# A change to a kernel

A Trainium2 kernel in Tile for eight cores. Each change is traced through the code before it is run; then its result is given, and at the end why.

## The inputs

From the reference program:

~~~python
kernel_name = 'mk_decoder_preln_d1_seqx_r4_526f86'
~~~

The reference program's inputs, by name, type and shape, before any split over the cores:

~~~text
x: bfloat16 [4, 512, 512]
ctx_2048: bfloat16 [4, 512, 512]
L0_attn_Wq: bfloat16 [512, 512]
L0_attn_Wk: bfloat16 [128, 512]
L0_attn_Wv: bfloat16 [128, 512]
L0_attn_Wo: bfloat16 [512, 512]
L0_ffn_w_gate: bfloat16 [2048, 512]
L0_ffn_w_up: bfloat16 [2048, 512]
L0_ffn_w_down: bfloat16 [512, 2048]
~~~

## The kernel

This version passes the check below.

~~~python
import numpy as np
from concourse import bass, mybir
from concourse.masks import make_identity
BF = mybir.dt.bfloat16
F32 = mybir.dt.float32
I8 = mybir.dt.int8
ACT = mybir.ActivationFunctionType
ALU = mybir.AluOpType
AX = mybir.AxisListType
GROUPS = [list(range(8))]
NEG = -1e30
MAGIC = 12582912.0
EPS = 1e-5
def input_shard_spec():
    c8 = ("core_a", "core_b", "hbm")
    return {
        "x": (("core_a", "core_b"), None, None),
        "ctx_2048": (("core_a", "core_b"), None, None),
        "L0_ffn_w_gate": (c8, None),
        "L0_ffn_w_up": (c8, None),
        "L0_ffn_w_down": (None, c8),
    }
def kernel(tc, ins, outs):
    nc = tc.nc
    out = outs[0]
    V, S, G, T_ = nc.vector, nc.scalar, nc.gpsimd, nc.tensor
    from contextlib import ExitStack
    with ExitStack() as es:
        cp = es.enter_context(tc.sbuf_pool(name="const", bufs=1))
        wk = es.enter_context(tc.sbuf_pool(name="work", bufs=2))
        w1 = es.enter_context(tc.sbuf_pool(name="work1", bufs=1))
        pp = es.enter_context(tc.sbuf_pool(name="probs", bufs=3))
        ps_x = es.enter_context(tc.psum_pool(name="ps_x", bufs=2))
        ps_s = es.enter_context(tc.psum_pool(name="ps_s", bufs=2))
        ps_o = es.enter_context(tc.psum_pool(name="ps_o", bufs=1))
        ps_m = es.enter_context(tc.psum_pool(name="ps_m", bufs=1))
        xn = cp.tile([128, 4, 512], BF, name="xn")
        for t in range(4):
            (nc.sync if t % 2 == 0 else nc.scalar).dma_start(
                out=xn[:, t], in_=ins["x"][0, t * 128:(t + 1) * 128, :])
        wnat = {}
        for n, q in (("L0_attn_Wq", nc.sync), ("L0_attn_Wk", nc.scalar), ("L0_attn_Wv", nc.scalar)):
            o = ins[n].shape[0]
            wnat[n] = cp.tile([128, o // 128, 512], BF, name=n)
            q.dma_start(out=wnat[n][:], in_=ins[n][:, :].rearrange("(t p) i -> p t i", p=128))
        fw = cp.tile([128, 3, 1024], BF, name="fw")
        nc.scalar.dma_start(out=fw[:, 0].rearrange("p (t i) -> p t i", t=2),
                            in_=ins["L0_ffn_w_gate"][:, :].rearrange("(t p) i -> p t i", p=128))
        nc.sync.dma_start(out=fw[:, 1].rearrange("p (t i) -> p t i", t=2),
                          in_=ins["L0_ffn_w_up"][:, :].rearrange("(t p) i -> p t i", p=128))
        nc.scalar.dma_start(out=fw[:, 2].rearrange("p (t i) -> p t i", t=4),
                            in_=ins["L0_ffn_w_down"][:, :].rearrange("(t p) i -> p t i", p=128))
        wo = cp.tile([128, 4, 512], BF, name="wo")
        nc.sync.dma_start(out=wo[:], in_=ins["L0_attn_Wo"][:, :].rearrange("(t p) i -> p t i", p=128))
        pid = nc.partition_id()
        par = pid % 2
        xo = cp.tile([128, 2, 512], BF, name="xo")
        co = cp.tile([128, 2, 512], BF, name="co")
        for dst, src in ((xo, ins["x"]), (co, ins["ctx_2048"])):
            v = src[0, :, :].rearrange("(t s w p) f -> s w p t f", t=2, s=2, w=2)
            for s in range(2):
                nc.sync.dma_start(out=dst[64 * s:64 * s + 64, :, :], in_=v[s, bass.ds(par, 1)])
        ident = cp.tile([128, 128], BF, name="ident")
        make_identity(nc, ident[:])
        ones = cp.tile([128, 128], F32, name="ones")
        G.memset(ones[:], 1.0)
        nhalf = cp.tile([128, 4], F32, name="nhalf")
        G.memset(nhalf[:], -0.5)
        ones_b = cp.tile([128, 128], BF, name="ones_b")
        G.memset(ones_b[:], 1.0)
        sel = cp.tile([128, 2, 4, 64], BF, name="sel")
        G.memset(sel[:], 0.0)
        big = cp.tile([128, 2, 192], BF, name="big")
        G.memset(big[:], 0.0)
        for i in range(4):
            v = sel[32 * i:32 * i + 32]
            G.affine_select(out=v, in_=v, compare_op=ALU.not_equal, fill=1.0, base=0,
                            pattern=[[-32, 2], [0, 4], [1, 64]], channel_multiplier=-1)
            v = big[32 * i:32 * i + 32]
            G.affine_select(out=v, in_=v, compare_op=ALU.is_ge, fill=NEG, base=64,
                            pattern=[[32, 2], [-1, 192]], channel_multiplier=1)
        mk = cp.tile([128, 2, 128], BF, name="mk")
        G.tensor_copy(mk[:], big[:, :, bass.ds(64 - par * 64, 128)])
        e16 = cp.tile([1, 4, 32], BF, name="e16")
        G.memset(e16[:], 0.0)
        G.memset(e16[:, :, 16:17], 1.0)
        onerow = cp.tile([1, 512], BF, name="onerow")
        G.memset(onerow[:], 1.0)
        mxh = [cp.tile([128, 2, 2, 2, 4, 32], BF, name="mxh%d" % T) for T in range(2)]
        for T in range(2):
            G.memset(mxh[T][:], 0.0)
        wqT = cp.tile([128, 4, 4, 8, 32], BF, name="wqT")
        V.memset(wqT[:], 0.0)
        wkT = cp.tile([128, 4, 8, 32], BF, name="wkT")
        V.memset(wkT[:], 0.0)
        vp = cp.tile([128, 4, 8, 17], BF, name="vp")
        G.memset(vp[:], 1.0)
        vT = cp.tile([128, 2, 4, 2, 65], BF, name="vT")
        G.memset(vT[:], 1.0)
        def layernorm_stats(src, n, tag):
            st = wk.tile([128, n, 6], F32, name="st" + tag)
            mv = wk.tile([128, n, 2], F32, name="mv" + tag)
            rs = wk.tile([128, n], F32, name="rs" + tag)
            for t in range(n):
                V.bn_stats(st[:, t], src(t))
                V.bn_aggr(mv[:, t], st[:, t])
            G.tensor_scalar(rs[:], mv[:, :, 1], EPS, None, ALU.add)
            G.tensor_tensor(rs[:], rs[:], nhalf[:, 0:n], ALU.pow)
            return mv, rs
        xl = cp.tile([128, 4, 512], BF, name="xl")
        xlT = cp.tile([128, 4, 512], BF, name="xlT")
        for t in range(4):
            mv, rs = layernorm_stats(lambda _: xn[:, t], 1, "a")
            V.tensor_scalar(xl[:, t], xn[:, t], mv[:, 0, 0:1], rs[:, 0:1], ALU.subtract, ALU.mult)
            pt = ps_x.tile([128, 4, 128], BF, name="x")
            for k in range(4):
                T_.transpose(pt[:, k], xl[:, t, k * 128:(k + 1) * 128], ident[:])
            V.tensor_copy(xlT[:, :, t * 128:(t + 1) * 128], pt[:])
        for k in range(4):
            pt = ps_x.tile([128, 4, 128], BF, name="x")
            for ob in range(4):
                T_.transpose(pt[:, ob], wnat["L0_attn_Wq"][:, ob, k * 128:(k + 1) * 128], ident[:])
            S.copy(wqT[:, k, :, :, 0:16].rearrange("p j g d -> p g j d"),
                          pt[:].rearrange("p b (g j d) -> p (b g) j d", g=2, j=4))
        pt = ps_x.tile([128, 4, 128], BF, name="x")
        for k in range(4):
            T_.transpose(pt[:, k], wnat["L0_attn_Wk"][:, 0, k * 128:(k + 1) * 128], ident[:])
        S.copy(wkT[:, :, :, 0:16], pt[:].rearrange("p k (g d) -> p k g d", d=16))
        wvT = cp.tile([128, 4, 128], BF, name="wvT")
        pt = ps_x.tile([128, 4, 128], BF, name="x")
        for k in range(4):
            T_.transpose(pt[:, k], wnat["L0_attn_Wv"][:, 0, k * 128:(k + 1) * 128], ident[:])
        S.copy(wvT[:], pt[:])
        qT = [cp.tile([128, 4, 4, 64], BF, name="qT%d" % s) for s in range(2)]
        kT = [cp.tile([128, 512], BF, name="kT%d" % s) for s in range(2)]
        own = xlT[:].rearrange("p k (t w q) -> p k t w q", t=4, w=2)
        for s in range(2):
            pm = ps_m.tile([128, 512], F32, name="mm")
            for k in range(4):
                T_.matmul(pm[:], wkT[:, k, 4 * s:4 * s + 4, :], xlT[:, k, :], start=(k == 0), stop=False)
            T_.matmul(pm[:], e16[:].rearrange("p c d -> p (c d)"), onerow[:], start=False, stop=True)
            S.copy(kT[s][:], pm[:])
            for jp in range(2):
                pm = ps_x.tile([128, 2, 4, 64], F32, name="x")
                for jj in range(2):
                    for k in range(4):
                        T_.matmul(pm[:, jj], wqT[:, k, 2 * jp + jj, 4 * s:4 * s + 4, :], own[:, k, :, bass.ds(par, 1), :],
                                  start=(k == 0), stop=(k == 3))
                (V.tensor_copy if jp else S.copy)(qT[s][:, :, 2 * jp:2 * jp + 2, :].rearrange("p t j q -> p j t q"), pm[:])
        pm = ps_m.tile([128, 4, 128], F32, name="mm")
        for t in range(4):
            for k in range(4):
                T_.matmul(pm[:, t], xlT[:, k, t * 128:(t + 1) * 128], wvT[:, k], start=(k == 0), stop=(k == 3))
        S.copy(vp[:, :, :, 0:16], pm[:].rearrange("p t (g d) -> p t g d", d=16))
        woT = cp.tile([128, 4, 512], BF, name="woT")
        for k in range(4):
            pt = ps_x.tile([128, 4, 128], BF, name="x")
            for ob in range(4):
                T_.transpose(pt[:, ob], wo[:, ob, k * 128:(k + 1) * 128], ident[:])
            S.copy(woT[:, k].rearrange("p (b o) -> p b o", b=4), pt[:])
        for T in range(2):
            pt = ps_x.tile([128, 4, 128], BF, name="x")
            for nb in range(4):
                T_.transpose(pt[:, nb], co[:, T, nb * 128:(nb + 1) * 128], ident[:])
            S.copy(vT[:, T, :, :, 0:64], pt[:].rearrange("p n (h c) -> p n h c", h=2))
        def max_pass(T, s):
            for t2 in range(2):
                t = 2 * T + t2
                W = (t + 1) * 128
                npk = 2 if t < 2 else 1
                for jp0 in range(0, 2, npk):
                    for c in range(4):
                        r = slice(32 * c, 32 * c + 32)
                        st = ps_x.tile([128, npk, W], F32, name="x")
                        for i in range(npk):
                            T_.matmul(st[:, i], qT[s][r, t, 2 * (jp0 + i):2 * (jp0 + i) + 2, :], kT[s][r, 0:W],
                                      start=True, stop=False)
                            for rb in range(2):
                                T_.matmul(st[:, i, W - 128:W], sel[r, rb, 0:2, :], mk[r, rb, :],
                                          start=False, stop=(rb == 1))
                        V.tensor_reduce(mxh[T][:, s, t2, jp0:jp0 + npk, c, 16], st[:], axis=AX.X, op=ALU.max, negate=True)
            q2 = wk.tile([128, 2, 4, 64], BF, name="q2_%d" % s)
            pt = ps_m.tile([128, 4, 128], BF, name="mm")
            for t2 in range(2):
                for jp in range(2):
                    T_.transpose(pt[:, t2 * 2 + jp], mxh[T][:, s, t2, jp].rearrange("p c d -> p (c d)"), ident[:])
            V.tensor_tensor(q2[:].rearrange("p t j q -> p (t j q)"), pt[:].rearrange("p a b -> p (a b)"),
                            qT[s][:, 2 * T:2 * T + 2].rearrange("p t j q -> p (t j q)"), ALU.add)
            return q2
        def exp_pass(T, s, q2, on):
            ot = ps_o.tile([128, 4, 4, 17], F32, name="o")
            first = True
            for c in range(4):
                g = 4 * s + c
                r = slice(32 * c, 32 * c + 32)
                prs = []
                for k0 in range(0, 2 * T + 2, 2):
                    st = ps_s.tile([128, 1024], F32, name="s")
                    pr = pp.tile([128, 1024], BF, name="p")
                    diag = k0 == 2 * T
                    q = q2[r].rearrange("p t j q -> p j t q")
                    T_.matmul(st[:, 0:512], kT[s][r, k0 * 128:(k0 + 1) * 128], q, start=True, stop=not diag)
                    if diag:
                        for rb in range(2):
                            T_.matmul(st[:, 0:512].rearrange("p (j t q) -> p j t q", j=4, t=2)[:, :, 0, :],
                                      mk[r, rb, :], sel[r, rb], start=False, stop=(rb == 1))
                        T_.matmul(st[:, 512:768], kT[s][r, (k0 + 1) * 128:(k0 + 2) * 128], q2[r, 1], start=True, stop=False)
                        for rb in range(2):
                            T_.matmul(st[:, 512:768], mk[r, rb, :], sel[r, rb], start=False, stop=(rb == 1))
                    else:
                        T_.matmul(st[:, 512:1024], kT[s][r, (k0 + 1) * 128:(k0 + 2) * 128], q, start=True, stop=True)
                    n = 768 if diag else 1024
                    S.activation(pr[:, 0:n], st[:, 0:n], ACT.Exp, scale=0.25)
                    prs.append(pr)
                for j in range(4):
                    for kt in range(2 * T + 1):
                        p0 = (kt % 2) * 512 + j * 128
                        T_.matmul(ot[:, c, j, :], prs[kt // 2][:, p0:p0 + 128], vp[:, kt, g, :],
                                  start=first, stop=False, skip_group_check=True)
                        first = False
                for j in range(4):
                    p0 = 512 + j * 64
                    T_.matmul(ot[64:128, c, j, :], prs[-1][:, p0:p0 + 64], vp[:, 2 * T + 1, g, :],
                              start=False, stop=True, skip_group_check=True)
            ov = ot[:].rearrange("p c j d -> p (c j) d")
            rr = wk.tile([128, 16], F32, name="rr")
            V.reciprocal(rr[:], ov[:, :, 16])
            V.tensor_tensor(on[:, s * 256:(s + 1) * 256].rearrange("p (a d) -> p a d", d=16), ov[:, :, 0:16],
                            rr[:].unsqueeze(2).to_broadcast([128, 16, 16]), ALU.mult)
        def attn_out(T, on):
            pt = ps_m.tile([128, 4, 128], BF, name="mm")
            for k in range(4):
                T_.transpose(pt[:, k], on[:, k * 128:(k + 1) * 128], ident[:])
            oT = wk.tile([128, 4, 128], BF, name="oT")
            S.copy(oT[:], pt[:])
            pm = ps_m.tile([128, 512], F32, name="mm")
            for k in range(4):
                T_.matmul(pm[:], oT[:, k], woT[:, k], start=(k == 0), stop=(k == 3))
            x2 = wk.tile([128, 512], F32, name="x2")
            V.tensor_tensor(x2[:], pm[:], xo[:, T], ALU.add)
            mv, rs = layernorm_stats(lambda _: x2[:], 1, "b")
            qx = wk.tile([128, 512], BF, name="qx")
            V.tensor_scalar(qx[:], x2[:], mv[:, 0, 0:1], rs[:, 0:1], ALU.subtract, ALU.mult)
            return x2, qx
        x3 = cp.tile([128, 2, 512], F32, name="x3")
        def xattn(T, x2, qx):
            rn = wk.tile([128, 4, 2, 64], BF, name="rn")
            dgs = []
            for hh in range(2):
                r = slice(64 * hh, 64 * hh + 64)
                nm = wk.tile([128, 4], F32, name="nm")
                dg = wk.tile([128, 4, 128], BF, name="dg")
                for mb in range(4):
                    st = ps_x.tile([128, 512], F32, name="x")
                    T_.matmul(st[:], qx[r, mb * 128:(mb + 1) * 128], co[r, T, :], start=True, stop=True)
                    V.tensor_reduce(nm[:, mb:mb + 1], st[:], axis=AX.X, op=ALU.max, negate=True)
                    G.tensor_scalar(dg[:, mb], ident[:], nm[:, mb:mb + 1], None, ALU.mult)
                dgs.append(dg)
            for hh in range(2):
                r = slice(64 * hh, 64 * hh + 64)
                dg = dgs[hh]
                prs = []
                for half in range(2):
                    st = ps_s.tile([128, 1024], F32, name="s")
                    pr = pp.tile([128, 1024], BF, name="p")
                    for n2 in range(2):
                        nb = 2 * half + n2
                        T_.matmul(st[:, n2 * 512:(n2 + 1) * 512], co[r, T, nb * 128:(nb + 1) * 128], qx[r, :],
                                  start=True, stop=False)
                    for n2 in range(2):
                        T_.matmul(st[:, n2 * 512:(n2 + 1) * 512], ones_b[:], dg[:], start=False, stop=True)
                    S.activation(pr[:], st[:], ACT.Exp, scale=0.125)
                    prs.append(pr)
                ot = ps_o.tile([128, 4, 65], F32, name="o")
                for mb in range(4):
                    for nb in range(4):
                        p0 = (nb % 2) * 512 + mb * 128
                        T_.matmul(ot[:, mb], prs[nb // 2][:, p0:p0 + 128], vT[:, T, nb, hh],
                                  start=(nb == 0), stop=(nb == 3))
                rx = wk.tile([128, 4], F32, name="rx")
                V.reciprocal(rx[:], ot[:, :, 64])
                V.tensor_tensor(rn[:, :, hh], ot[:, :, 0:64], rx[:].unsqueeze(2).to_broadcast([128, 4, 64]), ALU.mult)
            pt = ps_m.tile([128, 4, 128], BF, name="mm")
            for mb in range(4):
                T_.transpose(pt[:, mb], rn[:, mb].rearrange("p h c -> p (h c)"), ident[:])
            V.tensor_tensor(x3[:, T], x2[:], pt[:].rearrange("p a b -> p (a b)"), ALU.add)
        on0 = wk.tile([128, 512], BF, name="on")
        q2a = [max_pass(0, s) for s in range(2)]
        for s in range(2):
            exp_pass(0, s, q2a[s], on0)
        x20, qx0 = attn_out(0, on0)
        q2b0 = max_pass(1, 0)
        fwT = cp.tile([128, 3, 1024], BF, name="fwT")
        asum = cp.tile([128, 4], F32, name="asum")
        G.memset(asum[:], 0.0)
        junk = w1.tile([128, 1024], BF, name="junk")
        for m in range(3):
            S.activation(junk[:], fw[:, m], ACT.Abs, accum_out=asum[:, m:m + 1])
        pm = ps_m.tile([128, 4], F32, name="mm")
        T_.matmul(pm[:], ones[:], asum[:], start=True, stop=True)
        tot = cp.tile([128, 4], F32, name="tot")
        V.tensor_copy(tot[:], pm[:])
        tot_all = cp.tile([128, 8, 4], F32, name="tot_all")
        with tc.collective(replica_groups=GROUPS, shared_outs=[tot_all[:]], sems=1, stream="tot") as cc:
            (recv,) = cc.sems
            inc = cc.remote_dma_broadcast_einops(tot_all[:], tot[:], remote_sem=recv, repeat="R p f -> S p R f")
            cc.wait_inc(recv, inc, acquire=[tot_all[:]])
        wsc = cp.tile([128, 4], F32, name="wsc")
        V.tensor_reduce(wsc[:], tot_all[:].rearrange("p r f -> p f r"), axis=AX.X, op=ALU.add)
        V.tensor_scalar(wsc[:], wsc[:], 1.0 / 1048576.0, EPS, ALU.mult, ALU.add)
        thr = cp.tile([128, 2, 4], F32, name="thr")
        V.tensor_scalar(thr[:, 0], wsc[:], 0.5, None, ALU.mult)
        V.tensor_scalar(thr[:, 1], wsc[:], -0.5, None, ALU.mult)
        wq_all = cp.tile([128, 3, 8, 1024], BF, name="wq_all")
        wq_mine = cp.tile([128, 3, 1024], BF, name="wq_mine")
        for m in range(3):
            if m < 2:
                pt = ps_m.tile([128, 4, 2, 128], BF, name="mm")
                for k in range(4):
                    for ob in range(2):
                        T_.transpose(pt[:, k, ob], fw[:, m, ob * 512 + k * 128:ob * 512 + (k + 1) * 128], ident[:])
            else:
                pt = ps_m.tile([128, 2, 4, 128], BF, name="mm")
                for ii in range(2):
                    for ob in range(4):
                        T_.transpose(pt[:, ii, ob], fw[:, m, ob * 256 + ii * 128:ob * 256 + (ii + 1) * 128], ident[:])
            S.copy(fwT[:, m], pt[:].rearrange("p a b c -> p (a b c)"))
        for m in range(3):
            neg = w1.tile([128, 1024], BF, name="neg")
            V.tensor_scalar(neg[:], fwT[:, m], thr[:, 1, m:m + 1], None, ALU.is_lt)
            V.scalar_tensor_tensor(wq_mine[:, m], fwT[:, m], thr[:, 0, m:m + 1], neg[:], ALU.is_gt, ALU.subtract)
            with tc.collective(replica_groups=GROUPS, shared_outs=[wq_all[:, m]], sems=1, stream="w%d" % m) as cc:
                (recv,) = cc.sems
                inc = cc.remote_dma_broadcast_einops(wq_all[:, m], wq_mine[:, m], remote_sem=recv,
                                                     repeat="R p f -> S p R f")
                cc.wait_inc(recv, inc, acquire=[wq_all[:, m]])
        xattn(0, x20, qx0)
        q2b1 = max_pass(1, 1)
        on1 = wk.tile([128, 512], BF, name="on")
        exp_pass(1, 0, q2b0, on1)
        exp_pass(1, 1, q2b1, on1)
        x21, qx1 = attn_out(1, on1)
        xattn(1, x21, qx1)
        for T in range(2):
            mv, rs = layernorm_stats(lambda _: x3[:, T], 1, "c")
            xl3 = wk.tile([128, 512], F32, name="xl3")
            V.tensor_scalar(xl3[:], x3[:, T], mv[:, 0, 0:1], rs[:, 0:1], ALU.subtract, ALU.mult)
            sc = wk.tile([128, 8], F32, name="sc")
            V.tensor_reduce(sc[:, 0:1], xl3[:], axis=AX.X, op=ALU.max, apply_absolute_value=True)
            V.tensor_scalar(sc[:, 1:2], sc[:, 0:1], 1.0 / 127.0, EPS, ALU.mult, ALU.add)
            V.reciprocal(sc[:, 2:3], sc[:, 1:2])
            xq8 = wk.tile([128, 512], I8, name="xq8")
            xq = wk.tile([128, 512], BF, name="xq")
            V.tensor_scalar(xq8[:], xl3[:], sc[:, 2:3], None, ALU.mult)
            V.tensor_copy(xq[:], xq8[:])
            V.tensor_scalar(sc[:, 3:4], sc[:, 1:2], wsc[:, 0:1], 0.5, ALU.mult, ALU.mult)
            V.scalar_tensor_tensor(sc[:, 4:5], sc[:, 1:2], wsc[:, 1:2], sc[:, 3:4], ALU.mult, ALU.mult)
            pt = ps_m.tile([128, 4, 128], BF, name="mm")
            for k in range(4):
                T_.transpose(pt[:, k], xq[:, k * 128:(k + 1) * 128], ident[:])
            xqT = wk.tile([128, 4, 128], BF, name="xqT")
            S.copy(xqT[:], pt[:])
            h = wk.tile([128, 4, 512], BF, name="h")
            am = wk.tile([128, 4], F32, name="am")
            for oc in range(4):
                gu = []
                for m in range(2):
                    if T == 0:
                        st = ps_x.tile([128, 512], F32, name="x")
                    elif m == 0:
                        st2 = ps_s.tile([128, 2, 512], F32, name="s")
                        st = st2[:, 0]
                    else:
                        st = st2[:, 1]
                    w = wq_all[:, m].rearrange("p r (k o) -> p k r o", k=4)
                    for k in range(4):
                        T_.matmul(st[:], xqT[:, k], w[:, k, 2 * oc:2 * oc + 2, :], start=(k == 0), stop=(k == 3))
                    gu.append(st)
                th = wk.tile([128, 512], F32, name="th")
                S.activation(th[:], gu[0][:], ACT.Tanh, scale=sc[:, 3:4])
                a = wk.tile([128, 512], F32, name="a")
                V.scalar_tensor_tensor(a[:], th[:], 1.0, gu[0][:], ALU.add, ALU.mult)
                V.scalar_tensor_tensor(h[:, oc], a[:], sc[:, 4:5], gu[1][:], ALU.mult, ALU.mult)
                V.tensor_reduce(am[:, oc:oc + 1], h[:, oc], axis=AX.X, op=ALU.max, apply_absolute_value=True)
            V.tensor_reduce(sc[:, 5:6], am[:], axis=AX.X, op=ALU.max)
            V.tensor_scalar(sc[:, 6:7], sc[:, 5:6], 1.0 / 127.0, EPS, ALU.mult, ALU.add)
            V.reciprocal(sc[:, 7:8], sc[:, 6:7])
            dsc = wk.tile([128, 1], F32, name="dsc")
            V.tensor_scalar(dsc[:], sc[:, 6:7], wsc[:, 2:3], None, ALU.mult)
            hqT = wk.tile([128, 16, 128], BF, name="hqT")
            pm = ps_o.tile([128, 512], F32, name="o")
            for oc in range(4):
                h8 = wk.tile([128, 512], I8, name="h8")
                hq = wk.tile([128, 512], BF, name="hq")
                V.tensor_scalar(h8[:], h[:, oc], sc[:, 7:8], None, ALU.mult)
                (G if oc % 2 else V).tensor_copy(hq[:], h8[:])
                pt = ps_m.tile([128, 4, 128], BF, name="mm")
                for k in range(4):
                    T_.transpose(pt[:, k], hq[:, k * 128:(k + 1) * 128], ident[:])
                S.copy(hqT[:, oc * 4:oc * 4 + 4], pt[:])
                for i in range(oc * 4, oc * 4 + 4):
                    T_.matmul(pm[:], hqT[:, i], wq_all[:, 2, i // 2, (i % 2) * 512:(i % 2) * 512 + 512],
                              start=(i == 0), stop=(i == 15))
            y = wk.tile([128, 512], BF, name="y")
            V.scalar_tensor_tensor(y[:], pm[:], dsc[:], x3[:, T], ALU.mult, ALU.add)
            ya = w1.tile([128, 8, 512], BF, name="ya")
            with tc.collective(replica_groups=GROUPS, shared_outs=[ya[:]], sems=1, stream="y%d" % T) as cc:
                (recv,) = cc.sems
                inc = cc.remote_dma_broadcast_einops(ya[:], y[:], remote_sem=recv, repeat="R p f -> S p R f")
                cc.wait_inc(recv, inc, acquire=[ya[:]])
            ov = out[:, :, :].rearrange("b (t s w p) f -> t s p b w f", t=2, s=2, w=2)
            yv = ya[:].rearrange("p (b w) f -> p b w f", w=2)
            for s in range(2):
                for w in range(2):
                    (nc.sync if s == 0 else nc.scalar).dma_start(out=ov[T, s][:, :, w, :],
                                                                 in_=yv[64 * s:64 * s + 64, :, w, :])
~~~

## The check

Each version is built for the chip and then run in the instruction-level simulator with its race detector on. The run must end, and the outputs must be finite and agree with the reference within bounds. A version can fail by a data race, a semaphore race, a deadlock, NaN or inf, wrong values, a read of memory that it has not written, or a refusal by the build. The simulator fills memory that was never written with NaN and refuses most reads of bytes that still belong to an earlier tile. Tile gives a tile its slot at its first write; tiles of one tag take their slots in the order in which the code first writes them, while other ready work may be reordered; a deadlock over slots is found when the kernel is built. The race detector takes semaphore waits and drains, with what follows from them, as order. Queue order serves between TensorE's matmuls and transposes, except in the row-tile case below; on another engine it does not order a compute instruction's write after an earlier compute instruction's read, whatever the distance. It also counts as data races, when nothing orders them, two engines on one PSUM bank and 32-partition quadrant, reads included; two matmuls from different row tiles of one tiling mode into one bank and quadrant; and two Pool instructions in which different Q7 cores both read or both write the same 16 partitions, the cores being counted from each operand's start partition. A wait on an engine's compute instruction covers its earlier compute instructions. Most reads of SBUF or PSUM bytes last written under another tensor's name are refused, padding included.

## Change 1, to the kernel above

~~~diff
--- before.py
+++ after.py
@@ -29,9 +29,9 @@
         cp = es.enter_context(tc.sbuf_pool(name="const", bufs=1))
         wk = es.enter_context(tc.sbuf_pool(name="work", bufs=2))
         w1 = es.enter_context(tc.sbuf_pool(name="work1", bufs=1))
-        pp = es.enter_context(tc.sbuf_pool(name="probs", bufs=3))
-        ps_x = es.enter_context(tc.psum_pool(name="ps_x", bufs=2))
-        ps_s = es.enter_context(tc.psum_pool(name="ps_s", bufs=2))
+        pp = es.enter_context(tc.sbuf_pool(name="probs", bufs=6))
+        ps_x = es.enter_context(tc.psum_pool(name="ps_x", bufs=3))
+        ps_s = es.enter_context(tc.psum_pool(name="ps_s", bufs=3))
         ps_o = es.enter_context(tc.psum_pool(name="ps_o", bufs=1))
         ps_m = es.enter_context(tc.psum_pool(name="ps_m", bufs=1))
         xn = cp.tile([128, 4, 512], BF, name="xn")
@@ -62,41 +62,26 @@
                 nc.sync.dma_start(out=dst[64 * s:64 * s + 64, :, :], in_=v[s, bass.ds(par, 1)])
         ident = cp.tile([128, 128], BF, name="ident")
         make_identity(nc, ident[:])
-        ones = cp.tile([128, 128], F32, name="ones")
-        G.memset(ones[:], 1.0)
         nhalf = cp.tile([128, 4], F32, name="nhalf")
         G.memset(nhalf[:], -0.5)
+        wqT = cp.tile([128, 4, 4, 8, 32], BF, name="wqT")
+        V.memset(wqT[:].rearrange("p k j g d -> p (k j g d)").bitcast(F32), 0.0)
+        wkT = cp.tile([128, 4, 8, 32], BF, name="wkT")
+        V.memset(wkT[:].rearrange("p k g d -> p (k g d)").bitcast(F32), 0.0)
+        ones = cp.tile([128, 128], F32, name="ones")
+        V.memset(ones[:], 1.0)
         ones_b = cp.tile([128, 128], BF, name="ones_b")
-        G.memset(ones_b[:], 1.0)
-        sel = cp.tile([128, 2, 4, 64], BF, name="sel")
-        G.memset(sel[:], 0.0)
+        V.memset(ones_b[:], 1.0)
+        d32 = cp.tile([128, 32], BF, name="d32")
+        G.tensor_tensor(d32[:], ident[:, 0:32], ident[:, 32:64], ALU.add)
+        G.tensor_tensor(d32[:], d32[:], ident[:, 64:96], ALU.add)
+        G.tensor_tensor(d32[:], d32[:], ident[:, 96:128], ALU.add)
         big = cp.tile([128, 2, 192], BF, name="big")
-        G.memset(big[:], 0.0)
+        G.memset(big[:].rearrange("p a b -> p (a b)").bitcast(F32), 0.0)
         for i in range(4):
-            v = sel[32 * i:32 * i + 32]
-            G.affine_select(out=v, in_=v, compare_op=ALU.not_equal, fill=1.0, base=0,
-                            pattern=[[-32, 2], [0, 4], [1, 64]], channel_multiplier=-1)
             v = big[32 * i:32 * i + 32]
             G.affine_select(out=v, in_=v, compare_op=ALU.is_ge, fill=NEG, base=64,
                             pattern=[[32, 2], [-1, 192]], channel_multiplier=1)
-        mk = cp.tile([128, 2, 128], BF, name="mk")
-        G.tensor_copy(mk[:], big[:, :, bass.ds(64 - par * 64, 128)])
-        e16 = cp.tile([1, 4, 32], BF, name="e16")
-        G.memset(e16[:], 0.0)
-        G.memset(e16[:, :, 16:17], 1.0)
-        onerow = cp.tile([1, 512], BF, name="onerow")
-        G.memset(onerow[:], 1.0)
-        mxh = [cp.tile([128, 2, 2, 2, 4, 32], BF, name="mxh%d" % T) for T in range(2)]
-        for T in range(2):
-            G.memset(mxh[T][:], 0.0)
-        wqT = cp.tile([128, 4, 4, 8, 32], BF, name="wqT")
-        V.memset(wqT[:], 0.0)
-        wkT = cp.tile([128, 4, 8, 32], BF, name="wkT")
-        V.memset(wkT[:], 0.0)
-        vp = cp.tile([128, 4, 8, 17], BF, name="vp")
-        G.memset(vp[:], 1.0)
-        vT = cp.tile([128, 2, 4, 2, 65], BF, name="vT")
-        G.memset(vT[:], 1.0)
         def layernorm_stats(src, n, tag):
             st = wk.tile([128, n, 6], F32, name="st" + tag)
             mv = wk.tile([128, n, 2], F32, name="mv" + tag)
@@ -109,13 +94,25 @@
             return mv, rs
         xl = cp.tile([128, 4, 512], BF, name="xl")
         xlT = cp.tile([128, 4, 512], BF, name="xlT")
-        for t in range(4):
-            mv, rs = layernorm_stats(lambda _: xn[:, t], 1, "a")
-            V.tensor_scalar(xl[:, t], xn[:, t], mv[:, 0, 0:1], rs[:, 0:1], ALU.subtract, ALU.mult)
-            pt = ps_x.tile([128, 4, 128], BF, name="x")
-            for k in range(4):
-                T_.transpose(pt[:, k], xl[:, t, k * 128:(k + 1) * 128], ident[:])
-            V.tensor_copy(xlT[:, :, t * 128:(t + 1) * 128], pt[:])
+        e16 = cp.tile([1, 4, 32], BF, name="e16")
+        onerow = cp.tile([1, 512], BF, name="onerow")
+        mv, rs = layernorm_stats(lambda t: xn[:, t], 4, "a")
+        sel = cp.tile([128, 2, 4, 64], BF, name="sel")
+        G.memset(sel[:].rearrange("p a b c -> p (a b c)").bitcast(F32), 0.0)
+        for rb in range(2):
+            G.tensor_copy(sel[:, rb, :, 32 * rb:32 * rb + 32], d32[:].unsqueeze(1).to_broadcast([128, 4, 32]))
+        mk = cp.tile([128, 2, 128], BF, name="mk")
+        G.tensor_copy(mk[:], big[:, :, bass.ds(64 - par * 64, 128)])
+        G.memset(e16[:], 0.0)
+        G.memset(e16[:, :, 16:17], 1.0)
+        G.memset(onerow[:], 1.0)
+        mxh = [cp.tile([128, 2, 2, 2, 4, 32], BF, name="mxh%d" % T) for T in range(2)]
+        for T in range(2):
+            G.memset(mxh[T][:].rearrange("p a b c d e -> p (a b c d e)").bitcast(F32), 0.0)
+        vp = cp.tile([128, 4, 8, 17], BF, name="vp")
+        G.memset(vp[:, :, :, 16:17], 1.0)
+        vT = cp.tile([128, 2, 4, 2, 65], BF, name="vT")
+        G.memset(vT[:, :, :, :, 64:65], 1.0)
         for k in range(4):
             pt = ps_x.tile([128, 4, 128], BF, name="x")
             for ob in range(4):
@@ -131,6 +128,12 @@
         for k in range(4):
             T_.transpose(pt[:, k], wnat["L0_attn_Wv"][:, 0, k * 128:(k + 1) * 128], ident[:])
         S.copy(wvT[:], pt[:])
+        for t in range(4):
+            V.tensor_scalar(xl[:, t], xn[:, t], mv[:, t, 0:1], rs[:, t:t + 1], ALU.subtract, ALU.mult)
+            pt = ps_s.tile([128, 4, 128], BF, name="s")
+            for k in range(4):
+                T_.transpose(pt[:, k], xl[:, t, k * 128:(k + 1) * 128], ident[:])
+            V.tensor_copy(xlT[:, :, t * 128:(t + 1) * 128], pt[:])
         qT = [cp.tile([128, 4, 4, 64], BF, name="qT%d" % s) for s in range(2)]
         kT = [cp.tile([128, 512], BF, name="kT%d" % s) for s in range(2)]
         own = xlT[:].rearrange("p k (t w q) -> p k t w q", t=4, w=2)
@@ -169,16 +172,21 @@
                 W = (t + 1) * 128
                 npk = 2 if t < 2 else 1
                 for jp0 in range(0, 2, npk):
-                    for c in range(4):
-                        r = slice(32 * c, 32 * c + 32)
-                        st = ps_x.tile([128, npk, W], F32, name="x")
+                    for c0 in range(0, 4, 2):
+                        sts = [ps_x.tile([128, npk, W], F32, name="x") for _ in range(2)]
                         for i in range(npk):
-                            T_.matmul(st[:, i], qT[s][r, t, 2 * (jp0 + i):2 * (jp0 + i) + 2, :], kT[s][r, 0:W],
-                                      start=True, stop=False)
+                            for c in (c0, c0 + 1):
+                                r = slice(32 * c, 32 * c + 32)
+                                T_.matmul(sts[c - c0][:, i], qT[s][r, t, 2 * (jp0 + i):2 * (jp0 + i) + 2, :],
+                                          kT[s][r, 0:W], start=True, stop=False)
                             for rb in range(2):
-                                T_.matmul(st[:, i, W - 128:W], sel[r, rb, 0:2, :], mk[r, rb, :],
-                                          start=False, stop=(rb == 1))
-                        V.tensor_reduce(mxh[T][:, s, t2, jp0:jp0 + npk, c, 16], st[:], axis=AX.X, op=ALU.max, negate=True)
+                                for c in (c0, c0 + 1):
+                                    r = slice(32 * c, 32 * c + 32)
+                                    T_.matmul(sts[c - c0][:, i, W - 128:W], sel[r, rb, 0:2, :], mk[r, rb, :],
+                                              start=False, stop=(rb == 1))
+                        for c in (c0, c0 + 1):
+                            V.tensor_reduce(mxh[T][:, s, t2, jp0:jp0 + npk, c, 16], sts[c - c0][:], axis=AX.X,
+                                            op=ALU.max, negate=True)
             q2 = wk.tile([128, 2, 4, 64], BF, name="q2_%d" % s)
             pt = ps_m.tile([128, 4, 128], BF, name="mm")
             for t2 in range(2):
@@ -189,39 +197,52 @@
             return q2
         def exp_pass(T, s, q2, on):
             ot = ps_o.tile([128, 4, 4, 17], F32, name="o")
-            first = True
-            for c in range(4):
-                g = 4 * s + c
-                r = slice(32 * c, 32 * c + 32)
-                prs = []
-                for k0 in range(0, 2 * T + 2, 2):
-                    st = ps_s.tile([128, 1024], F32, name="s")
-                    pr = pp.tile([128, 1024], BF, name="p")
-                    diag = k0 == 2 * T
-                    q = q2[r].rearrange("p t j q -> p j t q")
-                    T_.matmul(st[:, 0:512], kT[s][r, k0 * 128:(k0 + 1) * 128], q, start=True, stop=not diag)
-                    if diag:
-                        for rb in range(2):
-                            T_.matmul(st[:, 0:512].rearrange("p (j t q) -> p j t q", j=4, t=2)[:, :, 0, :],
-                                      mk[r, rb, :], sel[r, rb], start=False, stop=(rb == 1))
-                        T_.matmul(st[:, 512:768], kT[s][r, (k0 + 1) * 128:(k0 + 2) * 128], q2[r, 1], start=True, stop=False)
-                        for rb in range(2):
-                            T_.matmul(st[:, 512:768], mk[r, rb, :], sel[r, rb], start=False, stop=(rb == 1))
+            state = {"first": True}
+            last = 2 * T + 1
+            def pv(k, cs, prs):
+                for c in cs:
+                    g = 4 * s + c
+                    for j in range(4):
+                        if k < last:
+                            T_.matmul(ot[:, c, j, :], prs[c - cs[0]][:, j * 128:j * 128 + 128], vp[:, k, g, :],
+                                      start=state["first"], stop=False, skip_group_check=True)
+                        else:
+                            p0 = (c - cs[0]) * 256 + j * 64
+                            T_.matmul(ot[64:128, c, j, :], prs[0][:, p0:p0 + 64], vp[:, k, g, :],
+                                      start=False, stop=True, skip_group_check=True)
+                        state["first"] = False
+            pend = []
+            for k in range(2 * T + 2):
+                for c0 in range(0, 4, 2):
+                    cs = (c0, c0 + 1)
+                    rr = [slice(32 * c, 32 * c + 32) for c in cs]
+                    ks = slice(k * 128, (k + 1) * 128)
+                    if k < last:
+                        sts = [ps_s.tile([128, 4, 2, 64], F32, name="s") for _ in cs]
+                        for st, r in zip(sts, rr):
+                            T_.matmul(st[:], kT[s][r, ks], q2[r].rearrange("p t j q -> p j t q"),
+                                      start=True, stop=(k < last - 1))
+                        if k == last - 1:
+                            for rb in range(2):
+                                for st, r in zip(sts, rr):
+                                    T_.matmul(st[:, :, 0, :], mk[r, rb, :], sel[r, rb], start=False, stop=(rb == 1))
                     else:
-                        T_.matmul(st[:, 512:1024], kT[s][r, (k0 + 1) * 128:(k0 + 2) * 128], q, start=True, stop=True)
-                    n = 768 if diag else 1024
-                    S.activation(pr[:, 0:n], st[:, 0:n], ACT.Exp, scale=0.25)
-                    prs.append(pr)
-                for j in range(4):
-                    for kt in range(2 * T + 1):
-                        p0 = (kt % 2) * 512 + j * 128
-                        T_.matmul(ot[:, c, j, :], prs[kt // 2][:, p0:p0 + 128], vp[:, kt, g, :],
-                                  start=first, stop=False, skip_group_check=True)
-                        first = False
-                for j in range(4):
-                    p0 = 512 + j * 64
-                    T_.matmul(ot[64:128, c, j, :], prs[-1][:, p0:p0 + 64], vp[:, 2 * T + 1, g, :],
-                              start=False, stop=True, skip_group_check=True)
+                        st = ps_s.tile([128, 2, 4, 64], F32, name="s")
+                        sts = [st]
+                        for i, r in enumerate(rr):
+                            T_.matmul(st[:, i], kT[s][r, ks], q2[r, 1], start=True, stop=False)
+                            for rb in range(2):
+                                T_.matmul(st[:, i], mk[r, rb, :], sel[r, rb], start=False, stop=(rb == 1))
+                    prs = []
+                    for st in sts:
+                        pr = pp.tile([128, 512], BF, name="p")
+                        S.activation(pr[:], st[:].rearrange("p a b c -> p (a b c)"), ACT.Exp, scale=0.25)
+                        prs.append(pr)
+                    pend.append((k, cs, prs))
+                    if len(pend) > 2:
+                        pv(*pend.pop(0))
+            for p in pend:
+                pv(*p)
             ov = ot[:].rearrange("p c j d -> p (c j) d")
             rr = wk.tile([128, 16], F32, name="rr")
             V.reciprocal(rr[:], ov[:, :, 16])
@@ -254,28 +275,23 @@
                     st = ps_x.tile([128, 512], F32, name="x")
                     T_.matmul(st[:], qx[r, mb * 128:(mb + 1) * 128], co[r, T, :], start=True, stop=True)
                     V.tensor_reduce(nm[:, mb:mb + 1], st[:], axis=AX.X, op=ALU.max, negate=True)
-                    G.tensor_scalar(dg[:, mb], ident[:], nm[:, mb:mb + 1], None, ALU.mult)
+                    V.tensor_scalar(dg[:, mb], ident[:], nm[:, mb:mb + 1], None, ALU.mult)
                 dgs.append(dg)
             for hh in range(2):
                 r = slice(64 * hh, 64 * hh + 64)
                 dg = dgs[hh]
                 prs = []
-                for half in range(2):
-                    st = ps_s.tile([128, 1024], F32, name="s")
-                    pr = pp.tile([128, 1024], BF, name="p")
-                    for n2 in range(2):
-                        nb = 2 * half + n2
-                        T_.matmul(st[:, n2 * 512:(n2 + 1) * 512], co[r, T, nb * 128:(nb + 1) * 128], qx[r, :],
-                                  start=True, stop=False)
-                    for n2 in range(2):
-                        T_.matmul(st[:, n2 * 512:(n2 + 1) * 512], ones_b[:], dg[:], start=False, stop=True)
+                for nb in range(4):
+                    st = ps_s.tile([128, 512], F32, name="s")
+                    pr = pp.tile([128, 512], BF, name="p")
+                    T_.matmul(st[:], co[r, T, nb * 128:(nb + 1) * 128], qx[r, :], start=True, stop=False)
+                    T_.matmul(st[:], ones_b[:], dg[:], start=False, stop=True)
                     S.activation(pr[:], st[:], ACT.Exp, scale=0.125)
                     prs.append(pr)
                 ot = ps_o.tile([128, 4, 65], F32, name="o")
                 for mb in range(4):
                     for nb in range(4):
-                        p0 = (nb % 2) * 512 + mb * 128
-                        T_.matmul(ot[:, mb], prs[nb // 2][:, p0:p0 + 128], vT[:, T, nb, hh],
+                        T_.matmul(ot[:, mb], prs[nb][:, mb * 128:mb * 128 + 128], vT[:, T, nb, hh],
                                   start=(nb == 0), stop=(nb == 3))
                 rx = wk.tile([128, 4], F32, name="rx")
                 V.reciprocal(rx[:], ot[:, :, 64])
@@ -284,12 +300,6 @@
             for mb in range(4):
                 T_.transpose(pt[:, mb], rn[:, mb].rearrange("p h c -> p (h c)"), ident[:])
             V.tensor_tensor(x3[:, T], x2[:], pt[:].rearrange("p a b -> p (a b)"), ALU.add)
-        on0 = wk.tile([128, 512], BF, name="on")
-        q2a = [max_pass(0, s) for s in range(2)]
-        for s in range(2):
-            exp_pass(0, s, q2a[s], on0)
-        x20, qx0 = attn_out(0, on0)
-        q2b0 = max_pass(1, 0)
         fwT = cp.tile([128, 3, 1024], BF, name="fwT")
         asum = cp.tile([128, 4], F32, name="asum")
         G.memset(asum[:], 0.0)
@@ -305,6 +315,10 @@
             (recv,) = cc.sems
             inc = cc.remote_dma_broadcast_einops(tot_all[:], tot[:], remote_sem=recv, repeat="R p f -> S p R f")
             cc.wait_inc(recv, inc, acquire=[tot_all[:]])
+        on0 = wk.tile([128, 512], BF, name="on")
+        q2a = [max_pass(0, s) for s in range(2)]
+        for s in range(2):
+            exp_pass(0, s, q2a[s], on0)
         wsc = cp.tile([128, 4], F32, name="wsc")
         V.tensor_reduce(wsc[:], tot_all[:].rearrange("p r f -> p f r"), axis=AX.X, op=ALU.add)
         V.tensor_scalar(wsc[:], wsc[:], 1.0 / 1048576.0, EPS, ALU.mult, ALU.add)
@@ -327,18 +341,21 @@
             S.copy(fwT[:, m], pt[:].rearrange("p a b c -> p (a b c)"))
         for m in range(3):
             neg = w1.tile([128, 1024], BF, name="neg")
+            pos = w1.tile([128, 1024], BF, name="pos")
             V.tensor_scalar(neg[:], fwT[:, m], thr[:, 1, m:m + 1], None, ALU.is_lt)
-            V.scalar_tensor_tensor(wq_mine[:, m], fwT[:, m], thr[:, 0, m:m + 1], neg[:], ALU.is_gt, ALU.subtract)
+            V.tensor_scalar(pos[:], fwT[:, m], thr[:, 0, m:m + 1], None, ALU.is_gt)
+            V.tensor_tensor(wq_mine[:, m], pos[:], neg[:], ALU.subtract)
             with tc.collective(replica_groups=GROUPS, shared_outs=[wq_all[:, m]], sems=1, stream="w%d" % m) as cc:
                 (recv,) = cc.sems
                 inc = cc.remote_dma_broadcast_einops(wq_all[:, m], wq_mine[:, m], remote_sem=recv,
                                                      repeat="R p f -> S p R f")
                 cc.wait_inc(recv, inc, acquire=[wq_all[:, m]])
+        on1 = wk.tile([128, 512], BF, name="on")
+        q2b = [max_pass(1, s) for s in range(2)]
+        for s in range(2):
+            exp_pass(1, s, q2b[s], on1)
+        x20, qx0 = attn_out(0, on0)
         xattn(0, x20, qx0)
-        q2b1 = max_pass(1, 1)
-        on1 = wk.tile([128, 512], BF, name="on")
-        exp_pass(1, 0, q2b0, on1)
-        exp_pass(1, 1, q2b1, on1)
         x21, qx1 = attn_out(1, on1)
         xattn(1, x21, qx1)
         for T in range(2):
@@ -365,13 +382,7 @@
             for oc in range(4):
                 gu = []
                 for m in range(2):
-                    if T == 0:
-                        st = ps_x.tile([128, 512], F32, name="x")
-                    elif m == 0:
-                        st2 = ps_s.tile([128, 2, 512], F32, name="s")
-                        st = st2[:, 0]
-                    else:
-                        st = st2[:, 1]
+                    st = (ps_s if m else ps_x).tile([128, 512], F32, name="s" if m else "x")
                     w = wq_all[:, m].rearrange("p r (k o) -> p k r o", k=4)
                     for k in range(4):
                         T_.matmul(st[:], xqT[:, k], w[:, k, 2 * oc:2 * oc + 2, :], start=(k == 0), stop=(k == 3))
~~~

### Trace

1. Hunks in order.
 - Pools: `probs` goes to 6 buffers, `ps_x` and `ps_s` to 3 each.
 - Setup: `sel` is built from a new `d32`; memsets are bitcast or moved to Vector; `vp` and `vT` get ones only in their last column.
 - Layernorm: one statistics call with n=4; the transposes of `xl` move to `ps_s`.
 - `max_pass`: two heads at a time, in two `x` tiles.
 - `exp_pass`: rewritten over k and head pairs, with one-bank `s` tiles and a `pend` queue.
 - `xattn`: `dg` is built on Vector; the `s` and `p` tiles are 512 wide.
 - Order: the `tot` collective comes before attention; `max_pass(1)` and `exp_pass(1)` come before `attn_out(0)`.
 - Quantization: new `pos` tile, with two instructions in place of one.
 - FFN: `st` comes from `ps_x` for m=0 and `ps_s` for m=1.

2. PSUM space. `x` is at most 512 fp32 (npk=2 with W=256, or npk=1 with W=512), one bank; three slots make 3 banks. `s` is at most `[128, 512]` F32, one bank; three slots make 3. `o` and `mm` take one each. The total is 8 banks, the whole of PSUM and no more.

3. SBUF space, bytes per partition.
 - `const`: inputs `xn`, three `wnat`, `fw`, `wo`, `xo`, `co` 24576; `ident` through `big` (with `nhalf` padded to 32, `wqT` 8192, `d32` 64) bring it to 36704; `xl` and `xlT` 44896; `e16` through `vT` 54976; `wvT`, `qT`, `kT`, `woT`, `x3` 70336; `fwT` and the small scale tiles 76736; `wq_all` 49152 and `wq_mine` 6144 give 132032.
 - `work`: 29248 per slot, 58496 for two.
 - `work1`: `junk`, `neg`, `pos` 6144 plus `ya` 8192, 14336.
 - `probs`: 6 × 1024 = 6144.
 - The sum is 211008. The Trainium skill's SBUF page gives 224 KiB less 16 KiB, that is about 208 KiB. It fits with about 1,800 bytes left, provided that `make_identity`, whose body is not printed, keeps nothing large.

4. Is the new `sel` the same? `d32` adds the four 32-column blocks of `ident`, so `d32[p, c]` is 1 where p % 32 == c. The copy puts it at columns 32·rb to 32·rb+31. The old select filled 1 where q = p' + 32·rb inside each 32-partition group. The bytes agree. All Pool operands of these adds start at partition 0, so each core keeps its own partitions. `big` keeps its memset, selects and copy, each later one depending on bytes the earlier wrote.

5. Are `vp` and `vT` fully written? `vp[:, :, :, 0:16]` and `vT[:, T, :, :, 0:64]` come from the scalar copies, and columns 16 and 64 from the memsets. No gap remains. The bitcast memsets cover even counts (4096, 1024, 384, 512, 1024 bf16 elements), and zero has the same bits.

6. Layernorm with n=4: `st[:, t]`, `mv[:, t]`, `rs[:, t:t + 1]` are each filled for t = 0..3 before the scale; `nhalf[:, 0:n]` is 4 wide. The statistics are right.

7. `max_pass`, T=0, t=0: for c0=0 two `x` tiles are taken. Rows 0:32 write `sts[0]`, rows 32:64 write `sts[1]`. The row tiles alternate, but each has its own bank. A slot returns only after the `tensor_reduce` has read it, so the next pair (rows 64 and 96) waits through Vector. Three slots serve two live tiles.

8. `exp_pass`, k < last. T=0 has last=1, so k=0 is the diagonal. `sts` has two tiles, one per head; `for st, r in zip(sts, rr)` sends rows 32·c0 to the first and 32·(c0+1) to the second. Again one bank per row tile. For T=1, k=0 and k=1 stop at once, k=2 takes the mask, k=3 is last.

9. `exp_pass`, k == last. Here one tile serves both heads:
 `st = ps_s.tile([128, 2, 4, 64], F32, name="s")`
 `for i, r in enumerate(rr): T_.matmul(st[:, i], kT[s][r, ks], q2[r, 1], start=True, stop=False)`
 Its size is 2·4·64·4 = 2048 bytes, exactly one bank. For c0=0: i=0 issues three matmuls with operands at partitions 0:32 (row tile 0) into columns 0–255; i=1 issues three with operands at 32:64 (row tile 32) into columns 256–511. All six have K=32 and 128 output partitions, so all share one tiling mode and cover all four quadrants. Is anything ordering the third matmul of i=0, `T_.matmul(st[:, i], mk[r, rb, :], sel[r, rb], ...)`, before the first of i=1?

10. The bytes are disjoint, so no data dependence arises. Both are on TensorE, so at most queue order is given. No activation lies between them: `S.activation` comes after the loop over i. The Trainium skill's PSUM page says that different row tiles cannot access one PSUM bank at the same time, that software must synchronize them, and that two such writes into one bank and quadrant raise the collision. The tensor engine page says matmuls on different row groups run concurrently, about 4 ns apart. The check names this pair as a data race. The previous version took a fresh `s` tile per head, so its row tiles were in separate banks or separated by the exp's read.

11. Does the pair depend on the schedule? The six matmuls are the only writers of the tile and each i-block is one row tile; with any issue order some row-0 and row-32 matmuls write the bank with nothing between. It happens first in `exp_pass(0, 0, ...)` at k=1, c0=0, and repeats for c0=2 (rows 64 and 96) and for T=1.

12. Remaining places. `pend` holds two entries when a new one writes, 4 `p` tiles plus 2 new, which is 6, so `probs` does not deadlock. `pv` starts the bank once, at k=0, c=0, j=0; later groups find clear bits and overwrite, and each `ot[64:128]` write adds to a group already begun. The `p0` values match the [i, j, q] and [j, t, q] layouts.

13. `xattn`: `prs[nb]` at `mb * 128` matches the 512-wide tiles; four `p` tiles fit in six. Its K=64 and K=128 matmuls in one bank are of different tiling modes, so the named rule does not cover them. `pos - neg` yields the same ternary value. `on0` and `on1` use two slots, with `attn_out(0, on0)` reading the first before any third is written. The FFN tiles `x` and `s` are one bank each.

14. Weighing: values, slots and written bytes appear sound. SBUF is tight but sums under the limit, leaving a small risk of a build refusal. The fault met in the run is the last key block's shared bank, written by two row tiles with only queue order between them. The forecast is a data race reported in the first `exp_pass`.

Verdict before the run: it fails with a data race (chance of passing: 5 in 100).

### Result

The version failed with a data race.

~~~text
concourse.bass_interp.WorkerRaceCondition: Worker process crashed during simulation: 1 (exit code 1), 2 (exit code 1), 3 (exit code 1), 4 (exit code 1), 5 (exit code 1), 6 (exit code 1), 7 (exit code 1), 8 (exit code 1)
Worker 1 raised bass_rust.PsumBankConflict: PSUM bank conflict (core 0): PE WRITE(s_579) and the earlier PE WRITE(s_579) both use PSUM bank 4, partitions 0-31, and nothing orders them: the earlier instruction is PE instruction #485 and engine PE is only synchronized with PE instructions through #461. PSUM collision: two Tensor Engine matmuls from different row tiles (stationary operands at SBUF partitions 0 and 32, tiling mode 32x128) write the same PSUM bank quadrant (partitions 0-127 and 0-127) without ordering. The PE array runs different row tiles of one tiling mode concurrently; on trn2 t [cut]
Prior Instruction I-582 :  PE Matmult out=[dt.float32@s_579_set:[[512, 128], [1, 256]]] in=[dt.bfloat16@sel_198_set+256:[[512, 32], [1, 256]], dt.bfloat16@mk_202_set+128:[[256, 32], [1, 128]]] start_tensor_calc=False stop_tensor_calc=True tile_size=(32, 128) tile_position=(0, 0) ldweights=False  layer=timed_kernel
Current Instruction I-583 :  PE Matmult out=[dt.float32@s_579_set+256:[[512, 128], [1, 256]]] in=[dt.bfloat16@q2_0_476_set+16640:[[512, 32], [1, 256]], dt.bfloat16@kT0_282_set+16512:[[512, 32], [1, 128]]] start_tensor_calc=True stop_tensor_calc=False tile_size=(32, 128) tile_position=(32, 0) ldweights=False  layer=timed_kernel
Prior Instruction Traceback:
File "kernel.py", line 321, in kernel
exp_pass(0, s, q2a[s], on0)
File "kernel.py", line 235, in exp_pass
T_.matmul(st[:, i], mk[r, rb, :], sel[r, rb], start=False, stop=(rb == 1))
~~~

## Trying a fix

Step 9 found it: I-582 (tile_position (0, 0), columns 0-255) and I-583 ((32, 0), columns 256-511) write s_579; kT0's offset 16512 is row 32, column 128, so k=1. The repair gives each head its own bank, with no wait inserted between heads.

~~~diff
--- before.py
+++ after.py
@@ -208,6 +208,6 @@
                                       start=state["first"], stop=False, skip_group_check=True)
                         else:
-                            p0 = (c - cs[0]) * 256 + j * 64
-                            T_.matmul(ot[64:128, c, j, :], prs[0][:, p0:p0 + 64], vp[:, k, g, :],
+                            p0 = j * 64
+                            T_.matmul(ot[64:128, c, j, :], prs[c - cs[0]][:, p0:p0 + 64], vp[:, k, g, :],
                                       start=False, stop=True, skip_group_check=True)
                         state["first"] = False
@@ -228,14 +228,14 @@
                                     T_.matmul(st[:, :, 0, :], mk[r, rb, :], sel[r, rb], start=False, stop=(rb == 1))
                     else:
-                        st = ps_s.tile([128, 2, 4, 64], F32, name="s")
-                        sts = [st]
-                        for i, r in enumerate(rr):
-                            T_.matmul(st[:, i], kT[s][r, ks], q2[r, 1], start=True, stop=False)
+                        sts = [ps_s.tile([128, 2, 4, 64], F32, name="s") for _ in cs]
+                        for st, r in zip(sts, rr):
+                            T_.matmul(st[:, 0], kT[s][r, ks], q2[r, 1], start=True, stop=False)
                             for rb in range(2):
-                                T_.matmul(st[:, i], mk[r, rb, :], sel[r, rb], start=False, stop=(rb == 1))
+                                T_.matmul(st[:, 0], mk[r, rb, :], sel[r, rb], start=False, stop=(rb == 1))
+                    n = 512 if k < last else 256
                     prs = []
                     for st in sts:
                         pr = pp.tile([128, 512], BF, name="p")
-                        S.activation(pr[:], st[:].rearrange("p a b c -> p (a b c)"), ACT.Exp, scale=0.25)
+                        S.activation(pr[:, 0:n], st[:].rearrange("p a b c -> p (a b c)")[:, 0:n], ACT.Exp, scale=0.25)
                         prs.append(pr)
                     pend.append((k, cs, prs))
~~~

Each last-block `s` tile is now written by one row tile, and a reused slot waits for its exp. Two live tiles fit three slots. Every `pend` entry now holds two `p` tiles, so three entries fill exactly six slots before the first is popped. Only columns 0-255 are written, exponentiated and read. Space is unchanged. The remaining risk is a second fault in the reordered later phases, which the first run did not reach; it looks modest. Chance of passing: 85 in 100.

The patched version passed the check.

The pass confirms that one bank per head clears the collision and that the check finds no second fault. It does not prove each reordered hunk alone, and the patched version was not run on a chip. The patch cures the fault: no bank holds two row tiles unordered. It gives up the packing, with two 256-column exps in place of one of 512 and half of each last-block `s` tile unused. The printed code shows no other place to mend.

## Why change 1 failed

The rule that decides stands in the check and in the Trainium skill's PSUM page: different row tiles of one tiling mode may not write one bank and quadrant unordered. Disjoint columns and queue order do not help.

In the first kernel's `exp_pass` no `s` tile served two heads, which protected these lines.

A chip would be harmed too: the skill reports error 1004 measured on trn2 at 4 or more columns, and these write 256.

The trace in hindsight. The forecast was right. Steps 9 and 10 decided it, and step 11's place holds.

Step 4, "each later one depending on bytes the earlier wrote", is loose: it holds from the memset to the selects and from the selects to the copy, but the four `big` selects write disjoint 32-partition groups, so none of them depends on another.

Step 7, "the next pair (rows 64 and 96) waits through Vector", is false on the t=0 trip it traces: the rows 64 tile takes the third slot, last held by the `vT` transposes for T=1 and freed by `S.copy`. Only the rows 96 tile waits for the rows 0 `tensor_reduce`.

Step 3 rested on the unprinted `make_identity`; the patched version keeps these pools and passed, which settles the space doubt.

To carry over. When a rewrite packs several matmuls into one PSUM bank, check whether their operands start at different 32-partition rows: disjoint columns of one bank and quadrant and TensorE queue order do not keep different row tiles of one tiling mode apart.
